# A change to a kernel

A Trainium2 kernel in raw Bass. Each change is traced through the code before it is run; then its result is given, and at the end why.

## The inputs

From the reference program:

~~~python
kernel_name = 'mk_gnn_preln_d1_gnn_r8_6d69e6'
~~~

The reference program's inputs, by name, type and shape:

~~~text
x: float32 [6250, 64]
src: int32 [200000]
dst: int32 [200000]
edge_attr_8: float32 [200000, 8]
L0_gnn_pp_W1: float32 [64, 64]
L0_gnn_pp_b1: float32 [64]
L0_gnn_pp_W2: float32 [64, 64]
L0_gnn_pp_b2: float32 [64]
L0_gnn_pi_W1: float32 [128, 64]
L0_gnn_pi_b1: float32 [64]
L0_gnn_pi_W2: float32 [64, 64]
L0_gnn_pi_b2: float32 [64]
L0_gnn_pi_W3: float32 [64, 512]
L0_gnn_ii_W1: float32 [64, 64]
L0_gnn_ii_b1: float32 [64]
L0_gnn_ii_W2: float32 [64, 64]
L0_gnn_ii_b2: float32 [64]
~~~

## The kernel

This version passes the check below. Parts that the changes do not touch are left out, as marked.

~~~python
from contextlib import ExitStack
import numpy as np
import concourse.bass as bass
from concourse import mybir
def program(nc, x, src, dst, edge_attr, pp_W1, pp_b1, pp_W2, pp_b2, pi_W1, pi_b1, pi_W2, pi_b2, pi_W3,
            ii_W1, ii_b1, ii_W2, ii_b2, out, u_tab, v_tab, loc_tab):
    f32, i32, u32, bf16 = mybir.dt.float32, mybir.dt.int32, mybir.dt.uint32, mybir.dt.bfloat16
    ALU, ACT, AX = mybir.AluOpType, mybir.ActivationFunctionType, mybir.AxisListType
    N, D = x.shape
    E, NB = edge_attr.shape
    P = 128
    EPS = 1e-5
    NPP = 50
    NP = N // NPP
    PAIRS = NPP // 2
    CHUNKS = [(q, min(4, PAIRS - q)) for q in range(0, PAIRS, 4)]
    HALVES = [(q, min(2, PAIRS - q)) for q in range(0, PAIRS, 2)]
    HPC = 2
    TILES = 4
    GE = P * TILES
    UN = 4
    NG = -(-E // (GE * UN)) * UN
    ITERS = NG // UN
    FULL = E // GE
    PART = (E - FULL * GE) // TILES
    RB = 4
    RQ = NG // RB
    W = 64
    BW = 512
    NBLK = -(-N // BW)
    F = NB * D
    FC = F // P
    NBT = TILES * NB
    QT = P // TILES
    PASSES = [1, 4, ITERS // 2]
    AHEAD = 2
    CUTS = [0, UN * PASSES[1] + AHEAD, UN * PASSES[2] + AHEAD, FULL]
    assert NP * NPP == N and RQ * RB == NG and RQ <= P and PART * TILES + FULL * GE == E and F == FC * P
    assert 3 * NB <= QT and 2 * D == P and 2 * W == P
    ctx = ExitStack()
    with ctx:
        def sb(name, shape, dt=f32):
            return ctx.enter_context(nc.sbuf_tensor(name, shape, dt))
        def sem(name):
            return ctx.enter_context(nc.semaphore(name))
        def sems(name, n):
            return [sem(f"{name}{i}") for i in range(n)]
        x_sb = sb("x_sb", [NP, NPP * D])
        basis = sb("basis", [P, (NG + 2) * NBT])
        src_e = sb("src_e", [P, (NG + UN) * TILES], i32)
        dst_e = sb("dst_e", [P, NG * TILES])
        loc_e = sb("loc_e", [P, NG * TILES])
        base_row = sb("base_row", [1, NG], i32)
# ... lines 54 to 56 left out
        iota_f = sb("iota_f", [P, BW])
        iota_i = sb("iota_i", [P, 2], i32)
        iota_p = sb("iota_p", [P, 1])
        iota_8 = sb("iota_8", [P, 1])
        spread = sb("spread", [P, NB, D], bf16)
        g_sb = sb("g_sb", [P, FC, D])
        w_out = sb("w_out", [D + 1, D])
        z_bias = sb("z_bias", [P, 1])
        s_bias = sb("s_bias", [P, 1])
# ... lines 66 to 68 left out
        u_rows = sb("u_rows", [P, UN, TILES, D])
# ... lines 70 to 80 left out
        tt_sb = sb("tt_sb", [P, 2, 2 * P])
# ... lines 82 to 91 left out
        wt = sb("wt", [D, 3, D])
        a12 = sb("a12", [D, 2, D])
        w3t = sb("w3t", [D, F])
# ... lines 95 to 97 left out
        uvw = sb("uvw", [P, 2, P])
        stats = sb("stats", [NP, 6, NPP])
        h_t = sb("h_t", [P, 2, 4 * NP])
        a_t = sb("a_t", [P, 2, 4 * NP])
        u_out = sb("u_out", [NP, 2, 4, D])
        v_parts = sb("v_parts", [NP, 2, 4, 3, D], bf16)
        v_rest = sb("v_rest", [NP, 2, 4, D])
        rowst = sb("rowst", [RQ, 4, RB])
        span1 = sb("span1", [1, 1])
        base_f = sb("base_f", [1, NG])
        ones1 = sb("ones1", [1, P])
        loc_rows = sb("loc_rows", [RQ, RB, TILES, P], bf16)
        src_rows = sb("src_rows", [RQ, RB, GE])
        dst_rows = sb("dst_rows", [RQ, RB, GE])
        src_raw = src_rows[:, :, :].bitcast(i32)
        dst_raw = dst_rows[:, :, :].bitcast(i32)
        dst_cut = st_sb[0:RQ, :, :]
        node_area = o_sb[0:NP, :, :, :].rearrange("p a c e -> p (a c e)")
        xn = node_area[:, 0:NPP * D].rearrange("p (i d) -> p i d", d=D)
        bn = node_area[:, NPP * D:NPP * (D + 6)].rearrange("p (i s) -> p i s", s=6)
        hot_blk = o_sb[:, 1, :, :]
        spread_ps = ctx.enter_context(nc.psum_tensor("spread_ps", [P, TILES, FC * P], f32))
        bank = [spread_ps[:, i, :] for i in range(TILES)] + [
            ctx.enter_context(nc.psum_tensor(f"bank{i}", [P, 512], f32))[:, :] for i in range(TILES, 8)]
# ... lines 122 to 126 left out
        weights_in = sem("weights_in")
        padded = sem("padded")
        zeroed = sem("zeroed")
        consts = sem("consts")
        rows_in = sem("rows_in")
        rows_f = sem("rows_f")
        basis_in = sems("basis_in", 3)
        ln = sem("ln")
        sq_done = sem("sq_done")
        normed_v = sem("normed_v")
        prep = sem("prep")
        wprep_pe = sem("wprep_pe")
        wprep_dve = sem("wprep_dve")
        ht_ps_ready = sem("ht_ps_ready")
        ht_ready = sem("ht_ready")
        a_ps_ready = sem("a_ps_ready")
        a_ready = sem("a_ready")
        uv_ps_ready = sem("uv_ps_ready")
        v_first = sem("v_first")
        v_rested = sem("v_rested")
        uv_ready = sem("uv_ready")
        v_split = sem("v_split")
        tables_out = sems("tables_out", 2)
        loc_out = sem("loc_out")
        cols_ps = sem("cols_ps")
        cols_read = sem("cols_read")
        flag_ready = sem("flag_ready")
        held = sem("held")
        idx_ready = sems("idx_ready", UN)
        u_in = sems("u_in", UN)
# ... lines 157 to 173 left out
        tt_ready = sems("tt_ready", UN)
        t_ps_ready = sems("t_ps_ready", UN)
# ... lines 176 to 197 left out
        def slot(u, lag):
            return (u - lag) % UN
        def count(it, u, lag):
            return it + 2 + (u - lag) // UN
        def dma_count(it, u, lag):
            return it + 1 + (u - lag) // UN
        def has(u, lag, first, last):
            return (not first or u >= lag) and (not last or u < lag)
        N_TAB = [16 * len(HALVES[i::2]) * 2 for i in range(2)]
        N_WEIGHT_DMAS = 17
        @block.sync
        def _(sp):
# ... lines 210 to 219 left out
                             idx[FULL * GE:E].rearrange("(q e) -> q e", q=1)).then_inc(rows_in, 16)
            bv = basis[:, :].rearrange("p (g f) -> p g f", f=NBT)
            def load_basis(k):
                lo, hi = CUTS[k:k + 2]
                sp.dma_start(bv[:, lo:hi, :], edge_attr[lo * GE:hi * GE, :].rearrange(
                    "(g p j) b -> p g (j b)", p=P, j=TILES)).then_inc(basis_in[k], 16)
            load_basis(0)
            sp.wait_ge(prep, 9)
            sp.dma_start(loc_tab.rearrange("(b q) e -> q b e", b=RB),
                         loc_rows[:, :, :, :].rearrange("q b j p -> q b (j p)")).then_inc(loc_out, 16)
            u_v = u_tab.rearrange("(p i) d -> p i d", i=NPP)
            v_v = v_tab.rearrange("(p i) w d -> p i (w d)", i=NPP)
            for h, (q0, n) in enumerate(HALVES):
                sp.wait_ge(uv_ready, h + 1)
                sp.dma_start(u_v[:, 2 * q0:2 * (q0 + n), :], u_out[:, h % 2, 0:2 * n, :]).then_inc(
                    tables_out[h % 2], 16)
                sp.wait_ge(v_split, h + 1)
                sp.dma_start(v_v[:, 2 * q0:2 * (q0 + n), :],
                             v_parts[:, h % 2, 0:2 * n, :, :].rearrange("p i w d -> p i (w d)")
                             ).then_inc(tables_out[h % 2], 16)
            sp.wait_ge(tables_out[0], N_TAB[0])
            sp.wait_ge(tables_out[1], N_TAB[1])
            sp.wait_ge(loc_out, 16)
            sp.wait_ge(cols_read, 2 * TILES + 3)
            sp.wait_ge(flag_ready, 1)
            is_fast = sp.value_load(fast[0:1, 0:1], min_val=0, max_val=1)
            def body(it, first, last):
                for u in range(UN):
                    if has(u, 0, first, last):
                        start = sp.value_load(base_row[0:1, bass.ds(it * UN + u, 1)], min_val=0, max_val=N - W)
                        if not first:
                            sp.wait_ge(hot_t_ready[u], count(it, u, UN))
                        sp.dma_start(loc_bc[:, u, :], loc_tab[bass.ds(it * UN + u, 1), :].to_broadcast(
                            [P, GE])).then_inc(loc_in[u], 16)
                        if not first:
                            sp.wait_ge(vt_ready[u], count(it, u, UN))
                        sp.dma_start(v_win[0:W, u, :, :], v_tab[bass.ds(start, W), 0:2, :]).then_inc(v_in[u], 16)
                        sp.dma_start(v_win[W:P, u, 0, :], v_tab[bass.ds(start, W), 2, :]).then_inc(v_in[u], 16)
            with sp.If(is_fast):
                body(0, True, False)
                load_basis(1)
                load_basis(2)
                sp.dma_start(bv[0:PART, FULL, :], edge_attr[FULL * GE:E, :].rearrange(
                    "(p j) b -> p (j b)", j=TILES)).then_inc(basis_in[2], 16)
                with sp.Fori(1, ITERS) as it:
                    body(it, False, False)
            with sp.Else():
                load_basis(1)
                load_basis(2)
                sp.dma_start(bv[0:PART, FULL, :], edge_attr[FULL * GE:E, :].rearrange(
                    "(p j) b -> p (j b)", j=TILES)).then_inc(basis_in[2], 16)
            ov = out.rearrange("(p i) d -> p (i d)", i=NPP)
            half = 24 * D
            sp.wait_ge(y_ready, 3)
# ... lines 274 to 278 left out
        def _(pool):
# ... lines 280 to 289 left out
            nc.gpsimd.memset(uvw[:], 0.0)
            nc.gpsimd.iota(iota_i[:, 0:1], pattern=[[0, 1]], base=0, channel_multiplier=1)
            pool.drain().then_inc(consts, 1)
            nc.gpsimd.iota(iota_f[:], pattern=[[1, BW]], base=0, channel_multiplier=0,
                           allow_small_or_imprecise_dtypes=True)
            nc.gpsimd.memset(v_win[:], 0.0)
            nc.gpsimd.memset(b_parts[:], 0.0)
            nc.gpsimd.memset(t_sb[:], 1.0)
            nc.gpsimd.memset(src_e[:, NG * TILES:], 0)
            nc.gpsimd.memset(acc[:], 0.0)
            pool.drain().then_inc(consts, 1)
            pool.wait_ge(tables_out[0], N_TAB[0])
            pool.wait_ge(tables_out[1], N_TAB[1])
            pool.wait_ge(flag_ready, 1)
            is_fast = pool.value_load(fast[0:1, 0:1], min_val=0, max_val=1)
            def body(it, first, last):
                for u in range(UN):
                    if has(u, 0, first, last):
                        pool.wait_ge(idx_ready[u], dma_count(it, u, 0))
                        if not first:
                            pool.wait_ge(ut_ps_ready[u], count(it, u, UN))
                        pool.sem_inc(held, 1)
                        for j in range(TILES):
                            pool.indirect_dma_start(
                                out=u_rows[:, u, j, :], out_offset=None, in_=u_tab[:, :],
                                in_offset=bass.IndirectOffsetOnAxis(ap=idx_u[:, u, j:j + 1].bitcast(u32), axis=0),
                            ).then_inc(u_in[u], 16)
# ... lines 317 to 335 left out
        def _(act):
# ... lines 337 to 346 left out
            act.wait_ge(padded, 1)
            act.dma_start(w1[0:D, 0:D], pp_W1).then_inc(weights_in, 16)
            act.dma_start(w1[D:P, D:P], pp_W1).then_inc(weights_in, 16)
            act.wait_ge(rows_in, 96)
            nc.scalar.copy(dst_rows[:, :, :], dst_raw).then_inc(rows_f, 1)
            act.wait_ge(ln, 5)
            nc.scalar.activation(stats[:, 4, :], stats[:, 3, :], ACT.Sqrt).then_inc(sq_done, 1)
            nc.scalar.copy(src_rows[:, :, :], src_raw).then_inc(rows_f, 1)
            def u_v_rows(h):
                n = HALVES[h][1]
                uv = bank[3 + h % 2][0:NP, 0:n * 4 * D].rearrange("p (i w d) -> p i w d", w=2, d=D)
                act.wait_ge(uv_ps_ready, h + 1)
                if h >= 2:
                    act.wait_ge(tables_out[h % 2], 32 * (h // 2))
                nc.scalar.copy(v_parts[:, h % 2, 0:2 * n, 0, :], uv[:, :, 1, :]).then_inc(v_first, 1)
                nc.scalar.copy(u_out[:, h % 2, 0:2 * n, :], uv[:, :, 0, :]).then_inc(uv_ready, 1)
            def v_second(h):
                n = HALVES[h][1]
                act.wait_ge(v_rested, h + 1)
                nc.scalar.copy(v_parts[:, h % 2, 0:2 * n, 2, :], v_rest[:, h % 2, 0:2 * n, :]).then_inc(v_first, 1)
            for c in range(len(CHUNKS) + 2):
                if c < len(CHUNKS):
                    n = CHUNKS[c][1] * NP
# ... lines 370 to 384 left out
                        u_v_rows(h)
                        if h >= 1:
                            v_second(h - 1)
            v_second(len(HALVES) - 1)
            act.wait_ge(consts, 3)
            act.wait_ge(flag_ready, 1)
            act.wait_ge(wprep_dve, 6)
            is_fast = act.value_load(fast[0:1, 0:1], min_val=0, max_val=1)
            def tanh_z(r):
                return nc.scalar.activation(tt_sb[:, r, :], z_ps, ACT.Tanh, bias=z_bias[:, 0:1])
# ... lines 395 to 405 left out
            def body(it, first, last):
                for u in range(UN):
                    if has(u, 0, first, last):
                        act.wait_ge(bt_ps_ready[u], count(it, u, 0))
                        if has(u, 2, first, False):
                            act.wait_ge(spread_ready[slot(u, 2)], count(it, u, 2))
                        nc.scalar.copy(bt_sb[:, u % 2, :], bt_ps).then_inc(bt_ready[u], 1)
                        nc.scalar.copy(idx_u[:, u, :], src_e[:, bass.ds(((it + 1) * UN + u) * TILES, TILES)]
                                       ).then_inc(idx_ready[u], 1)
                        if has(u, 2, first, False):
                            act.wait_ge(s2_ready[slot(u, 2)], count(it, u, 2))
                        copy_st(ut_sb[:, u % 2, :]).then_inc(ut_ready[u], 1)
                    if has(u, 2, first, last):
                        k = slot(u, 2)
                        act.wait_ge(z_ready[k], count(it, u, 2))
                        if has(u, 4, first, False):
                            act.wait_ge(t_ps_ready[slot(u, 4)], count(it, u, 4))
                        tanh_z(k % 2).then_inc(tt_ready[k], 1)
                        act.wait_ge(t_ps_ready[k], count(it, u, 2))
                        if has(u, 4, first, False):
                            act.wait_ge(seg_ready[slot(u, 4)], count(it, u, 4))
                        copy_t(k % 2).then_inc(t_ready[k], 1)
# ... lines 428 to 446 left out
        def _(dve):
# ... lines 448 to 475 left out
                    last = nc.vector.tensor_scalar(xn[:, i, :], x3[:, i, :], stats[:, 0, i:i + 1],
                                                   stats[:, 5, i:i + 1], ALU.subtract, ALU.mult)
                last.then_inc(normed_v, 1)
            dve.wait_ge(wprep_pe, 1)
            nc.vector.tensor_copy(wt[:].rearrange("p a d -> p (a d)"), bank[6][0:D, 0:3 * D])
            nc.vector.tensor_copy(w3t[:], bank[7][0:D, :]).then_inc(wprep_dve, 1)
            dve.wait_ge(wprep_pe, 2)
            nc.vector.tensor_copy(a12[:].rearrange("p a d -> p (a d)"), bank[6][0:D, 0:2 * D]).then_inc(wprep_dve, 1)
            dve.wait_ge(wprep_pe, 3)
            nc.vector.tensor_copy(uvw[0:D, 0, :], bank[6][0:D, 128:128 + P])
            nc.vector.tensor_copy(uvw[D:P, 1, :], bank[6][D:P, 128:128 + P]).then_inc(wprep_dve, 1)
            nc.vector.tensor_copy(s_bias[:], bank[6][:, 0:1]).then_inc(wprep_dve, 1)
            nc.vector.tensor_copy(g_sb[:].rearrange("p c d -> p (c d)"), bank[7][:, 0:FC * D]).then_inc(wprep_dve, 1)
            dve.wait_ge(ln, 7)
            dve.wait_ge(consts, 3)
            nc.vector.tensor_scalar(spread[:], iota_f[:, 0:NB].unsqueeze(2).to_broadcast([P, NB, D]), iota_8[:, 0:1], None, ALU.is_equal).then_inc(wprep_dve, 1)
            def split_v(halves):
                for h in halves:
                    n = HALVES[h][1]
                    uv = bank[3 + h % 2][0:NP, 0:n * 4 * D].rearrange("p (i w d) -> p i w d", w=2, d=D)
                    r, parts = v_rest[:, h % 2, 0:2 * n, :], v_parts[:, h % 2, 0:2 * n]
                    dve.wait_ge(v_first, 2 * h + 1)
                    dve.wait_ge(uv_ready, h + 1)
                    nc.vector.tensor_tensor(r, uv[:, :, 1, :], parts[:, :, 0, :], ALU.subtract).then_inc(v_rested, 1)
            def finish_v(halves):
                for h in halves:
                    n = HALVES[h][1]
                    r, parts = v_rest[:, h % 2, 0:2 * n, :], v_parts[:, h % 2, 0:2 * n]
                    dve.wait_ge(v_first, min(2 * h + 3, 2 * len(HALVES)))
                    nc.vector.tensor_tensor(parts[:, :, 1, :], r, parts[:, :, 2, :], ALU.subtract).then_inc(v_split, 1)
            dve.wait_ge(rows_f, 1)
            nc.vector.tensor_reduce(out=rowst[:, 0, :], in_=dst_rows[:], axis=AX.X, op=ALU.min).then_inc(prep, 1)
            nc.vector.scalar_tensor_tensor(out=dst_cut, in0=dst_rows[:], scalar=float(N), in1=dst_rows[:],
                                           op0=ALU.is_lt, op1=ALU.mult).then_inc(prep, 1)
            dve.wait_ge(prep, 2)
            nc.vector.tensor_reduce(out=rowst[:, 1, :], in_=dst_cut, axis=AX.X, op=ALU.max).then_inc(prep, 1)
            nc.vector.tensor_scalar(rowst[:, 2, :], rowst[:, 0, :], float(N - W), None, ALU.min).then_inc(prep, 1)
            dve.wait_ge(prep, 4)
            nc.vector.tensor_tensor(rowst[:, 3, :], rowst[:, 1, :], rowst[:, 2, :], ALU.subtract).then_inc(prep, 1)
            for b in range(RB):
                nc.vector.tensor_scalar(loc_rows[:, b, :, :], dst_rows[:, b, :].rearrange("q (p j) -> q j p", j=TILES),
                                        rowst[:, 2, b:b + 1], None, ALU.subtract).then_inc(prep, 1)
            sv = src_e[:, 0:NG * TILES].rearrange("p (g j) -> p g j", j=TILES)
            dv = dst_e[:, :].rearrange("p (g j) -> p g j", j=TILES)
            for h in range(len(HALVES)):
                split_v([h])
                if h >= 1:
                    finish_v([h - 1])
            finish_v([len(HALVES) - 1])
            for k in range(2 * TILES):
                dve.wait_ge(cols_ps, k + 1)
                dest = (sv if k < TILES else dv)[:, :, k % TILES]
                nc.vector.tensor_copy(dest, bank[6 + k % 2][:, 0:NG]).then_inc(cols_read, 1)
            dve.wait_ge(cols_ps, 2 * TILES + 1)
            nc.vector.tensor_reduce(out=span1[:, 0:1], in_=bank[6][0:1, 0:NG], axis=AX.X,
                                    op=ALU.max).then_inc(cols_read, 1)
            nc.vector.tensor_copy(base_f[:], bank[7][0:1, 0:NG]).then_inc(cols_read, 1)
            dve.wait_ge(cols_read, 2 * TILES + 1)
            nc.vector.tensor_scalar(fast[:], span1[:, 0:1], float(W), None, ALU.is_lt).then_inc(flag_ready, 1)
            nc.vector.tensor_copy(base_row[:], bank[7][0:1, 0:NG]).then_inc(cols_read, 1)
            dve.wait_ge(consts, 3)
            dve.wait_ge(flag_ready, 1)
            is_fast = dve.value_load(fast[0:1, 0:1], min_val=0, max_val=1)
            def window_destinations():
                dve.wait_ge(cols_ps, 2 * TILES + 2)
                nc.vector.tensor_tensor(loc_e[:, :].rearrange("p (g j) -> p g j", j=TILES), dv,
                                        bank[6][:, 0:NG].unsqueeze(2).to_broadcast([P, NG, TILES]),
                                        ALU.subtract).then_inc(cols_read, 1)
                dve.wait_ge(cols_read, 2 * TILES + 4)
            def products(r):
                return nc.vector.tensor_tensor(
                    o_sb[:, r, :, :].rearrange("p c (j e) -> p j c e", j=TILES),
# ... lines 548 to 554 left out
            def split_first(n, s, used):
                parts, _ = split_views(s)
                if used is not None:
                    dve.wait_ge(bt_ps_ready[s + 1], used)
                nc.vector.tensor_copy(parts[:, :, :, 0:NB], split_values(n)).then_inc(part1[s], 1)
            def split_rest(n, s, made):
                parts, left = split_views(s)
                dve.wait_ge(part1[s], made)
                nc.vector.tensor_tensor(left, split_values(n), parts[:, :, :, 0:NB], ALU.subtract
                                        ).then_inc(rest[s], 1)
            def split_second(s, made):
                parts, left = split_views(s)
                dve.wait_ge(rest[s], made)
                nc.vector.tensor_copy(parts[:, :, :, NB:2 * NB], left).then_inc(part2[s], 1)
            def split_third(s, made):
                parts, left = split_views(s)
                dve.wait_ge(part2[s], made)
                nc.vector.tensor_tensor(parts[:, :, :, 2 * NB:3 * NB], left, parts[:, :, :, NB:2 * NB],
                                        ALU.subtract).then_inc(part3[s], 1)
# ... lines 574 to 624 left out
            with dve.If(is_fast):
# ... lines 626 to 629 left out
                    nc.vector.tensor_copy(idx_u[:, k, :], src_e[:, k * TILES:(k + 1) * TILES]
                                          ).then_inc(idx_ready[k], 1)
                window_destinations()
                dve.wait_ge(basis_in[0], 16)
                split_first(0, 0, None)
                split_rest(0, 0, 2)
                split_second(0, 2)
                split_third(0, 2)
                body(0, True, False)
                for k in range(3):
                    if k:
                        dve.wait_ge(basis_in[k], 16 * k)
                    with dve.Fori(PASSES[k], (PASSES + [ITERS])[k + 1]) as it:
                        body(it, False, False)
                body(ITERS, False, True)
                for k in range(UN):
                    dve.wait_ge(acc_done[k], ITERS + 1)
            with dve.Else():
                window_destinations()
                for k in range(3):
                    dve.wait_ge(basis_in[k], 16 * max(k, 1))
                dve.sem_inc(g_seg, 1)
                with dve.Fori(0, NG) as g:
                    nc.vector.tensor_copy(idx_u[:, 0, :], src_e[:, bass.ds(g * TILES, TILES)])
# ... lines 654 to 696 left out
        def _(pe):
            TWICE = (slice(0, D), slice(D, P))
# ... lines 699 to 703 left out
                last = nc.tensor.transpose(bank[7][0:D, b * D:(b + 1) * D],
                                           w3[:].rearrange("k (c b) -> k b c", b=NB)[:, b, :], ident[0:D, 0:D])
            last.then_inc(wprep_pe, 1)
            pe.wait_ge(wprep_dve, 1)
            for k in range(2):
                last = nc.tensor.matmul(bank[6][0:D, k * D:(k + 1) * D], wt[:, 1 + k, :], p2[:], start=True,
                                        stop=True)
            last.then_inc(wprep_pe, 1)
            for c in range(FC):
                nc.tensor.matmul(bank[7][:, c * D:(c + 1) * D], w3t[:, c * P:(c + 1) * P], iw1[:], start=True,
                                 stop=True)
            pe.wait_ge(wprep_dve, 2)
            for half in TWICE:
                const = bank[6][half, 0:1]
                nc.tensor.matmul(const, a12[:, 0, :], b2col[:], start=True, stop=False)
# ... lines 719 to 723 left out
            last.then_inc(wprep_pe, 1)
            def columns(k):
                rows = src_rows if k < TILES else dst_rows
                if k >= 2:
                    pe.wait_ge(cols_read, k - 1)
                for b in range(RB):
                    last = nc.tensor.transpose(
                        bank[6 + k % 2][:, b * RQ:(b + 1) * RQ],
                        rows[:, b, :].rearrange("q (p j) -> q j p", j=TILES)[:, k % TILES, :], ident[0:RQ, 0:RQ])
                last.then_inc(cols_ps, 1)
            for c in range(len(CHUNKS) + 2):
# ... lines 735 to 753 left out
                if c >= 2:
                    k = c - 2
                    pe.wait_ge(a_ready, k + 1)
                    pe.wait_ge(wprep_dve, 5)
                    for h in range(HPC * k, min(HPC * (k + 1), len(HALVES))):
                        q0, n = HALVES[h]
                        if h >= 2:
# ... lines 761 to 765 left out
                                                    a_t[:, k % 2, at:at + NP],
                                                    uvw[:].rearrange("p a c -> p (a c)"), start=True, stop=True)
                        last.then_inc(uv_ps_ready, 1)
            pe.wait_ge(rows_f, 2)
            for k in range(2 * TILES):
                columns(k)
            pe.wait_ge(prep, 5)
            pe.wait_ge(cols_read, 2 * TILES)
            for b in range(RB):
                for r, k in ((3, 6), (2, 7)):
                    last = nc.tensor.transpose(bank[k][0:1, b * RQ:(b + 1) * RQ], rowst[:, r, b:b + 1],
                                               ident[0:RQ, 0:RQ])
            last.then_inc(cols_ps, 1)
            pe.wait_ge(cols_read, 2 * TILES + 2)
            nc.tensor.matmul(bank[6][:, 0:NG], ones1[:], base_f[:], start=True, stop=True).then_inc(cols_ps, 1)
            pe.wait_ge(cols_read, 2 * TILES + 4)
            pe.wait_ge(wprep_dve, 6)
            pe.wait_ge(uv_ready, len(HALVES))
            pe.wait_ge(v_split, len(HALVES))
            pe.wait_ge(consts, 3)
# ... lines 786 to 810 left out
            def t_transposes(r):
                for q in range(2):
                    last = nc.tensor.transpose(t_ps[:, q * P:(q + 1) * P], tt_sb[:, r, q * P:(q + 1) * P], ident[:])
                return last
            def body(it, first, last_pass):
                for u in range(UN):
# ... lines 817 to 842 left out
                                last = nc.tensor.matmul(vt_ps[half, :], v_win[:, u, w, :], hot_t[:, u % 2, :],
                                                        start=(w == 0), stop=(w == 1))
                        last.then_inc(vt_ready[u], 1)
                    if has(u, 2, first, last_pass):
                        k = slot(u, 2)
                        pe.wait_ge(tt_ready[k], count(it, u, 2))
                        t_transposes(k % 2).then_inc(t_ps_ready[k], 1)
                    if has(u, 3, first, last_pass):
                        k = slot(u, 3)
                        pe.wait_ge(t_ready[k], count(it, u, 3))
# ... lines 853 to 856 left out
                            last = nc.tensor.matmul(seg_ps, t_sb[:, k % 2, j, :], hot[:, k, j, :],
                                                    start=(j == 0), stop=(j == TILES - 1))
                        last.then_inc(seg_ready[k], 1)
            with pe.If(is_fast):
                for k in range(UN):
                    for s in (vt_ready, ut_ps_ready, bt_ps_ready, spread_ready, z_ready, t_ps_ready, seg_ready):
                        pe.sem_inc(s[k], 1)
# ... lines 864 to 894 left out
NAMES = ["x", "src", "dst", "edge_attr_8"] + ["L0_gnn_" + n for n in (
    "pp_W1", "pp_b1", "pp_W2", "pp_b2", "pi_W1", "pi_b1", "pi_W2", "pi_b2", "pi_W3", "ii_W1", "ii_b1", "ii_W2",
    "ii_b2")]
def kernel(**inputs):
# ... lines 899 to 902 left out
    aps = [nc.dram_tensor(n, arrays[n].shape, mybir.dt.from_np(arrays[n].dtype), kind="ExternalInput").ap()
# ... lines 904 to 906 left out
    out = nc.dram_tensor("out", (n_nodes, d), f32, kind="ExternalOutput").ap()
    u_tab = nc.dram_tensor("u_tab", (n_nodes, d), f32).ap()
    v_tab = nc.dram_tensor("v_tab", (n_nodes, 3, d), mybir.dt.bfloat16).ap()
    loc_tab = nc.dram_tensor("loc_tab", (392, 512), mybir.dt.bfloat16).ap()
# ... lines 911 to 914 left out
~~~

## The check

Each version is built for the chip and then run in the instruction-level simulator with its race detector on. The run must end, and the outputs must be finite and agree with the reference within bounds. A version can fail by a data race, a semaphore race, a deadlock, NaN or inf, wrong values, a read of memory that it has not written, or a refusal by the build. The simulator fills memory that was never written with NaN and refuses most reads of bytes that still belong to an earlier tile.

## Change 1, to the kernel above

~~~diff
--- before.py
+++ after.py
@@ -32,9 +32,11 @@
     FC = F // P
     NBT = TILES * NB
     QT = P // TILES
-    PASSES = [1, 4, ITERS // 2]
     AHEAD = 2
-    CUTS = [0, UN * PASSES[1] + AHEAD, UN * PASSES[2] + AHEAD, FULL]
+    NR = 4
+    EARLY = 4
+    PIECE = -(-FULL // (len(HALVES) + EARLY))
+    PIECES = [(lo, min(lo + PIECE, FULL)) for lo in range(0, FULL, PIECE)]
     assert NP * NPP == N and RQ * RB == NG and RQ <= P and PART * TILES + FULL * GE == E and F == FC * P
     assert 3 * NB <= QT and 2 * D == P and 2 * W == P
     ctx = ExitStack()
@@ -46,7 +48,7 @@
         def sems(name, n):
             return [sem(f"{name}{i}") for i in range(n)]
         x_sb = sb("x_sb", [NP, NPP * D])
-        basis = sb("basis", [P, (NG + 2) * NBT])
+        basis = sb("basis", [P, (NG + AHEAD) * NBT])
         src_e = sb("src_e", [P, (NG + UN) * TILES], i32)
         dst_e = sb("dst_e", [P, NG * TILES])
         loc_e = sb("loc_e", [P, NG * TILES])
@@ -99,9 +101,9 @@
         stats = sb("stats", [NP, 6, NPP])
         h_t = sb("h_t", [P, 2, 4 * NP])
         a_t = sb("a_t", [P, 2, 4 * NP])
-        u_out = sb("u_out", [NP, 2, 4, D])
-        v_parts = sb("v_parts", [NP, 2, 4, 3, D], bf16)
-        v_rest = sb("v_rest", [NP, 2, 4, D])
+        v_parts = sb("v_parts", [NP, NR, 4, 3, D], bf16)
+        u_out = u_rows[0:NP, 0:NR, 0:4, :]
+        v_rest = tt_sb[0:NP, :, :].rearrange("p r (i d) -> p r i d", d=D)
         rowst = sb("rowst", [RQ, 4, RB])
         span1 = sb("span1", [1, 1])
         base_f = sb("base_f", [1, NG])
@@ -115,6 +117,8 @@
         node_area = o_sb[0:NP, :, :, :].rearrange("p a c e -> p (a c e)")
         xn = node_area[:, 0:NPP * D].rearrange("p (i d) -> p i d", d=D)
         bn = node_area[:, NPP * D:NPP * (D + 6)].rearrange("p (i s) -> p i s", s=6)
+        src_gj = src_e[:, 0:NG * TILES].rearrange("p (g j) -> p g j", j=TILES)
+        dst_gj = dst_e[:, :].rearrange("p (g j) -> p g j", j=TILES)
         hot_blk = o_sb[:, 1, :, :]
         spread_ps = ctx.enter_context(nc.psum_tensor("spread_ps", [P, TILES, FC * P], f32))
         bank = [spread_ps[:, i, :] for i in range(TILES)] + [
@@ -130,13 +134,16 @@
         consts = sem("consts")
         rows_in = sem("rows_in")
         rows_f = sem("rows_f")
-        basis_in = sems("basis_in", 3)
+        rows_cut = sem("rows_cut")
+        basis_in = sem("basis_in")
         ln = sem("ln")
         sq_done = sem("sq_done")
         normed_v = sem("normed_v")
         prep = sem("prep")
         wprep_pe = sem("wprep_pe")
-        wprep_dve = sem("wprep_dve")
+        wprep_act = sem("wprep_act")
+        spread_made = sem("spread_made")
+        loc_made = sem("loc_made")
         ht_ps_ready = sem("ht_ps_ready")
         ht_ready = sem("ht_ready")
         a_ps_ready = sem("a_ps_ready")
@@ -146,10 +153,12 @@
         v_rested = sem("v_rested")
         uv_ready = sem("uv_ready")
         v_split = sem("v_split")
-        tables_out = sems("tables_out", 2)
+        tables_out = sems("tables_out", NR)
         loc_out = sem("loc_out")
         cols_ps = sem("cols_ps")
         cols_read = sem("cols_read")
+        starts_ps = sem("starts_ps")
+        starts_read = sem("starts_read")
         flag_ready = sem("flag_ready")
         held = sem("held")
         idx_ready = sems("idx_ready", UN)
@@ -203,7 +212,7 @@
             return it + 1 + (u - lag) // UN
         def has(u, lag, first, last):
             return (not first or u >= lag) and (not last or u < lag)
-        N_TAB = [16 * len(HALVES[i::2]) * 2 for i in range(2)]
+        N_TAB = [16 * len(HALVES[i::NR]) * 2 for i in range(NR)]
         N_WEIGHT_DMAS = 17
         @block.sync
         def _(sp):
@@ -220,27 +229,34 @@
                              idx[FULL * GE:E].rearrange("(q e) -> q e", q=1)).then_inc(rows_in, 16)
             bv = basis[:, :].rearrange("p (g f) -> p g f", f=NBT)
             def load_basis(k):
-                lo, hi = CUTS[k:k + 2]
+                lo, hi = PIECES[k]
                 sp.dma_start(bv[:, lo:hi, :], edge_attr[lo * GE:hi * GE, :].rearrange(
-                    "(g p j) b -> p g (j b)", p=P, j=TILES)).then_inc(basis_in[k], 16)
-            load_basis(0)
-            sp.wait_ge(prep, 9)
-            sp.dma_start(loc_tab.rearrange("(b q) e -> q b e", b=RB),
-                         loc_rows[:, :, :, :].rearrange("q b j p -> q b (j p)")).then_inc(loc_out, 16)
+                    "(g p j) b -> p g (j b)", p=P, j=TILES)).then_inc(basis_in, 16)
+            sp.wait_ge(weights_in, 16 * N_WEIGHT_DMAS)
+            for k in range(EARLY):
+                load_basis(k)
             u_v = u_tab.rearrange("(p i) d -> p i d", i=NPP)
             v_v = v_tab.rearrange("(p i) w d -> p i (w d)", i=NPP)
             for h, (q0, n) in enumerate(HALVES):
                 sp.wait_ge(uv_ready, h + 1)
-                sp.dma_start(u_v[:, 2 * q0:2 * (q0 + n), :], u_out[:, h % 2, 0:2 * n, :]).then_inc(
-                    tables_out[h % 2], 16)
+                sp.dma_start(u_v[:, 2 * q0:2 * (q0 + n), :], u_out[:, h % NR, 0:2 * n, :]).then_inc(
+                    tables_out[h % NR], 16)
                 sp.wait_ge(v_split, h + 1)
                 sp.dma_start(v_v[:, 2 * q0:2 * (q0 + n), :],
-                             v_parts[:, h % 2, 0:2 * n, :, :].rearrange("p i w d -> p i (w d)")
-                             ).then_inc(tables_out[h % 2], 16)
-            sp.wait_ge(tables_out[0], N_TAB[0])
-            sp.wait_ge(tables_out[1], N_TAB[1])
+                             v_parts[:, h % NR, 0:2 * n, :, :].rearrange("p i w d -> p i (w d)")
+                             ).then_inc(tables_out[h % NR], 16)
+                if EARLY + h < len(PIECES):
+                    load_basis(EARLY + h)
+                if h == len(HALVES) // 2:
+                    sp.wait_ge(loc_made, 1)
+                    sp.dma_start(loc_tab.rearrange("(b q) e -> q b e", b=RB),
+                                 loc_rows[:, :, :, :].rearrange("q b j p -> q b (j p)")).then_inc(loc_out, 16)
+            sp.dma_start(bv[0:PART, FULL, :], edge_attr[FULL * GE:E, :].rearrange(
+                "(p j) b -> p (j b)", j=TILES)).then_inc(basis_in, 16)
+            for i in range(NR):
+                sp.wait_ge(tables_out[i], N_TAB[i])
             sp.wait_ge(loc_out, 16)
-            sp.wait_ge(cols_read, 2 * TILES + 3)
+            sp.wait_ge(starts_read, 3)
             sp.wait_ge(flag_ready, 1)
             is_fast = sp.value_load(fast[0:1, 0:1], min_val=0, max_val=1)
             def body(it, first, last):
@@ -257,17 +273,8 @@
                         sp.dma_start(v_win[W:P, u, 0, :], v_tab[bass.ds(start, W), 2, :]).then_inc(v_in[u], 16)
             with sp.If(is_fast):
                 body(0, True, False)
-                load_basis(1)
-                load_basis(2)
-                sp.dma_start(bv[0:PART, FULL, :], edge_attr[FULL * GE:E, :].rearrange(
-                    "(p j) b -> p (j b)", j=TILES)).then_inc(basis_in[2], 16)
                 with sp.Fori(1, ITERS) as it:
                     body(it, False, False)
-            with sp.Else():
-                load_basis(1)
-                load_basis(2)
-                sp.dma_start(bv[0:PART, FULL, :], edge_attr[FULL * GE:E, :].rearrange(
-                    "(p j) b -> p (j b)", j=TILES)).then_inc(basis_in[2], 16)
             ov = out.rearrange("(p i) d -> p (i d)", i=NPP)
             half = 24 * D
             sp.wait_ge(y_ready, 3)
@@ -290,6 +297,13 @@
             nc.gpsimd.memset(uvw[:], 0.0)
             nc.gpsimd.iota(iota_i[:, 0:1], pattern=[[0, 1]], base=0, channel_multiplier=1)
             pool.drain().then_inc(consts, 1)
+            pool.wait_ge(rows_in, 96)
+            nc.gpsimd.tensor_copy(dst_rows[:, :, :], dst_raw).then_inc(rows_f, 1)
+            pool.wait_ge(rows_f, 1)
+            nc.gpsimd.tensor_scalar(dst_cut, dst_rows[:, :, :], float(N), None, ALU.is_lt).then_inc(rows_cut, 1)
+            pool.wait_ge(rows_cut, 1)
+            nc.gpsimd.tensor_tensor(dst_cut, dst_cut, dst_rows[:, :, :], ALU.mult).then_inc(rows_cut, 1)
+            nc.gpsimd.tensor_copy(src_rows[:, :, :], src_raw).then_inc(rows_f, 1)
             nc.gpsimd.iota(iota_f[:], pattern=[[1, BW]], base=0, channel_multiplier=0,
                            allow_small_or_imprecise_dtypes=True)
             nc.gpsimd.memset(v_win[:], 0.0)
@@ -298,8 +312,13 @@
             nc.gpsimd.memset(src_e[:, NG * TILES:], 0)
             nc.gpsimd.memset(acc[:], 0.0)
             pool.drain().then_inc(consts, 1)
-            pool.wait_ge(tables_out[0], N_TAB[0])
-            pool.wait_ge(tables_out[1], N_TAB[1])
+            pool.wait_ge(prep, 2)
+            for b in range(RB):
+                nc.gpsimd.tensor_scalar(loc_rows[:, b, :, :], dst_rows[:, b, :].rearrange("q (p j) -> q j p", j=TILES),
+                                        rowst[:, 2, b:b + 1], None, ALU.subtract)
+            pool.drain().then_inc(loc_made, 1)
+            for i in range(NR):
+                pool.wait_ge(tables_out[i], N_TAB[i])
             pool.wait_ge(flag_ready, 1)
             is_fast = pool.value_load(fast[0:1, 0:1], min_val=0, max_val=1)
             def body(it, first, last):
@@ -347,23 +366,30 @@
             act.wait_ge(padded, 1)
             act.dma_start(w1[0:D, 0:D], pp_W1).then_inc(weights_in, 16)
             act.dma_start(w1[D:P, D:P], pp_W1).then_inc(weights_in, 16)
-            act.wait_ge(rows_in, 96)
-            nc.scalar.copy(dst_rows[:, :, :], dst_raw).then_inc(rows_f, 1)
             act.wait_ge(ln, 5)
             nc.scalar.activation(stats[:, 4, :], stats[:, 3, :], ACT.Sqrt).then_inc(sq_done, 1)
-            nc.scalar.copy(src_rows[:, :, :], src_raw).then_inc(rows_f, 1)
+            act.wait_ge(wprep_pe, 1)
+            nc.scalar.copy(wt[:].rearrange("p a d -> p (a d)"), bank[6][0:D, 0:3 * D])
+            nc.scalar.copy(w3t[:], bank[7][0:D, :]).then_inc(wprep_act, 1)
+            act.wait_ge(wprep_pe, 2)
+            nc.scalar.copy(a12[:].rearrange("p a d -> p (a d)"), bank[6][0:D, 0:2 * D]).then_inc(wprep_act, 1)
+            act.wait_ge(wprep_pe, 3)
+            nc.scalar.copy(uvw[0:D, 0, :], bank[6][0:D, 128:128 + P])
+            nc.scalar.copy(uvw[D:P, 1, :], bank[6][D:P, 128:128 + P])
+            nc.scalar.copy(s_bias[:], bank[6][:, 0:1])
+            nc.scalar.copy(g_sb[:].rearrange("p c d -> p (c d)"), bank[7][:, 0:FC * D]).then_inc(wprep_act, 1)
             def u_v_rows(h):
                 n = HALVES[h][1]
                 uv = bank[3 + h % 2][0:NP, 0:n * 4 * D].rearrange("p (i w d) -> p i w d", w=2, d=D)
                 act.wait_ge(uv_ps_ready, h + 1)
-                if h >= 2:
-                    act.wait_ge(tables_out[h % 2], 32 * (h // 2))
-                nc.scalar.copy(v_parts[:, h % 2, 0:2 * n, 0, :], uv[:, :, 1, :]).then_inc(v_first, 1)
-                nc.scalar.copy(u_out[:, h % 2, 0:2 * n, :], uv[:, :, 0, :]).then_inc(uv_ready, 1)
+                if h >= NR:
+                    act.wait_ge(tables_out[h % NR], 32 * (h // NR))
+                nc.scalar.copy(v_parts[:, h % NR, 0:2 * n, 0, :], uv[:, :, 1, :]).then_inc(v_first, 1)
+                nc.scalar.copy(u_out[:, h % NR, 0:2 * n, :], uv[:, :, 0, :]).then_inc(uv_ready, 1)
             def v_second(h):
                 n = HALVES[h][1]
                 act.wait_ge(v_rested, h + 1)
-                nc.scalar.copy(v_parts[:, h % 2, 0:2 * n, 2, :], v_rest[:, h % 2, 0:2 * n, :]).then_inc(v_first, 1)
+                nc.scalar.copy(v_parts[:, h % NR, 0:2 * n, 2, :], v_rest[:, h % 2, 0:2 * n, :]).then_inc(v_first, 1)
             for c in range(len(CHUNKS) + 2):
                 if c < len(CHUNKS):
                     n = CHUNKS[c][1] * NP
@@ -385,10 +411,13 @@
                         u_v_rows(h)
                         if h >= 1:
                             v_second(h - 1)
+                    for k in range(2 * (c - 2), min(2 * (c - 1), 2 * TILES)):
+                        act.wait_ge(cols_ps, k + 1)
+                        dest = (src_gj if k < TILES else dst_gj)[:, :, k % TILES]
+                        nc.scalar.copy(dest, bank[6 + k % 2][:, 0:NG]).then_inc(cols_read, 1)
             v_second(len(HALVES) - 1)
             act.wait_ge(consts, 3)
             act.wait_ge(flag_ready, 1)
-            act.wait_ge(wprep_dve, 6)
             is_fast = act.value_load(fast[0:1, 0:1], min_val=0, max_val=1)
             def tanh_z(r):
                 return nc.scalar.activation(tt_sb[:, r, :], z_ps, ACT.Tanh, bias=z_bias[:, 0:1])
@@ -476,72 +505,54 @@
                     last = nc.vector.tensor_scalar(xn[:, i, :], x3[:, i, :], stats[:, 0, i:i + 1],
                                                    stats[:, 5, i:i + 1], ALU.subtract, ALU.mult)
                 last.then_inc(normed_v, 1)
-            dve.wait_ge(wprep_pe, 1)
-            nc.vector.tensor_copy(wt[:].rearrange("p a d -> p (a d)"), bank[6][0:D, 0:3 * D])
-            nc.vector.tensor_copy(w3t[:], bank[7][0:D, :]).then_inc(wprep_dve, 1)
-            dve.wait_ge(wprep_pe, 2)
-            nc.vector.tensor_copy(a12[:].rearrange("p a d -> p (a d)"), bank[6][0:D, 0:2 * D]).then_inc(wprep_dve, 1)
-            dve.wait_ge(wprep_pe, 3)
-            nc.vector.tensor_copy(uvw[0:D, 0, :], bank[6][0:D, 128:128 + P])
-            nc.vector.tensor_copy(uvw[D:P, 1, :], bank[6][D:P, 128:128 + P]).then_inc(wprep_dve, 1)
-            nc.vector.tensor_copy(s_bias[:], bank[6][:, 0:1]).then_inc(wprep_dve, 1)
-            nc.vector.tensor_copy(g_sb[:].rearrange("p c d -> p (c d)"), bank[7][:, 0:FC * D]).then_inc(wprep_dve, 1)
             dve.wait_ge(ln, 7)
             dve.wait_ge(consts, 3)
-            nc.vector.tensor_scalar(spread[:], iota_f[:, 0:NB].unsqueeze(2).to_broadcast([P, NB, D]), iota_8[:, 0:1], None, ALU.is_equal).then_inc(wprep_dve, 1)
+            nc.vector.tensor_scalar(spread[:], iota_f[:, 0:NB].unsqueeze(2).to_broadcast([P, NB, D]),
+                                    iota_8[:, 0:1], None, ALU.is_equal).then_inc(spread_made, 1)
             def split_v(halves):
                 for h in halves:
                     n = HALVES[h][1]
                     uv = bank[3 + h % 2][0:NP, 0:n * 4 * D].rearrange("p (i w d) -> p i w d", w=2, d=D)
-                    r, parts = v_rest[:, h % 2, 0:2 * n, :], v_parts[:, h % 2, 0:2 * n]
+                    r, parts = v_rest[:, h % 2, 0:2 * n, :], v_parts[:, h % NR, 0:2 * n]
                     dve.wait_ge(v_first, 2 * h + 1)
                     dve.wait_ge(uv_ready, h + 1)
                     nc.vector.tensor_tensor(r, uv[:, :, 1, :], parts[:, :, 0, :], ALU.subtract).then_inc(v_rested, 1)
             def finish_v(halves):
                 for h in halves:
                     n = HALVES[h][1]
-                    r, parts = v_rest[:, h % 2, 0:2 * n, :], v_parts[:, h % 2, 0:2 * n]
+                    r, parts = v_rest[:, h % 2, 0:2 * n, :], v_parts[:, h % NR, 0:2 * n]
                     dve.wait_ge(v_first, min(2 * h + 3, 2 * len(HALVES)))
                     nc.vector.tensor_tensor(parts[:, :, 1, :], r, parts[:, :, 2, :], ALU.subtract).then_inc(v_split, 1)
             dve.wait_ge(rows_f, 1)
             nc.vector.tensor_reduce(out=rowst[:, 0, :], in_=dst_rows[:], axis=AX.X, op=ALU.min).then_inc(prep, 1)
-            nc.vector.scalar_tensor_tensor(out=dst_cut, in0=dst_rows[:], scalar=float(N), in1=dst_rows[:],
-                                           op0=ALU.is_lt, op1=ALU.mult).then_inc(prep, 1)
-            dve.wait_ge(prep, 2)
+            dve.wait_ge(prep, 1)
+            nc.vector.tensor_scalar(rowst[:, 2, :], rowst[:, 0, :], float(N - W), None, ALU.min).then_inc(prep, 1)
+            dve.wait_ge(rows_cut, 2)
             nc.vector.tensor_reduce(out=rowst[:, 1, :], in_=dst_cut, axis=AX.X, op=ALU.max).then_inc(prep, 1)
-            nc.vector.tensor_scalar(rowst[:, 2, :], rowst[:, 0, :], float(N - W), None, ALU.min).then_inc(prep, 1)
-            dve.wait_ge(prep, 4)
+            dve.wait_ge(prep, 3)
             nc.vector.tensor_tensor(rowst[:, 3, :], rowst[:, 1, :], rowst[:, 2, :], ALU.subtract).then_inc(prep, 1)
-            for b in range(RB):
-                nc.vector.tensor_scalar(loc_rows[:, b, :, :], dst_rows[:, b, :].rearrange("q (p j) -> q j p", j=TILES),
-                                        rowst[:, 2, b:b + 1], None, ALU.subtract).then_inc(prep, 1)
-            sv = src_e[:, 0:NG * TILES].rearrange("p (g j) -> p g j", j=TILES)
-            dv = dst_e[:, :].rearrange("p (g j) -> p g j", j=TILES)
             for h in range(len(HALVES)):
                 split_v([h])
                 if h >= 1:
                     finish_v([h - 1])
             finish_v([len(HALVES) - 1])
-            for k in range(2 * TILES):
-                dve.wait_ge(cols_ps, k + 1)
-                dest = (sv if k < TILES else dv)[:, :, k % TILES]
-                nc.vector.tensor_copy(dest, bank[6 + k % 2][:, 0:NG]).then_inc(cols_read, 1)
-            dve.wait_ge(cols_ps, 2 * TILES + 1)
+            dve.wait_ge(starts_ps, 1)
             nc.vector.tensor_reduce(out=span1[:, 0:1], in_=bank[6][0:1, 0:NG], axis=AX.X,
-                                    op=ALU.max).then_inc(cols_read, 1)
-            nc.vector.tensor_copy(base_f[:], bank[7][0:1, 0:NG]).then_inc(cols_read, 1)
-            dve.wait_ge(cols_read, 2 * TILES + 1)
+                                    op=ALU.max).then_inc(starts_read, 1)
+            nc.vector.tensor_copy(base_f[:], bank[7][0:1, 0:NG]).then_inc(starts_read, 1)
+            dve.wait_ge(starts_read, 1)
             nc.vector.tensor_scalar(fast[:], span1[:, 0:1], float(W), None, ALU.is_lt).then_inc(flag_ready, 1)
-            nc.vector.tensor_copy(base_row[:], bank[7][0:1, 0:NG]).then_inc(cols_read, 1)
+            nc.vector.tensor_copy(base_row[:], bank[7][0:1, 0:NG]).then_inc(starts_read, 1)
             dve.wait_ge(consts, 3)
             dve.wait_ge(flag_ready, 1)
+            dve.wait_ge(cols_read, 2 * TILES)
             is_fast = dve.value_load(fast[0:1, 0:1], min_val=0, max_val=1)
             def window_destinations():
-                dve.wait_ge(cols_ps, 2 * TILES + 2)
-                nc.vector.tensor_tensor(loc_e[:, :].rearrange("p (g j) -> p g j", j=TILES), dv,
+                dve.wait_ge(starts_ps, 2)
+                nc.vector.tensor_tensor(loc_e[:, :].rearrange("p (g j) -> p g j", j=TILES), dst_gj,
                                         bank[6][:, 0:NG].unsqueeze(2).to_broadcast([P, NG, TILES]),
-                                        ALU.subtract).then_inc(cols_read, 1)
-                dve.wait_ge(cols_read, 2 * TILES + 4)
+                                        ALU.subtract).then_inc(starts_read, 1)
+                dve.wait_ge(starts_read, 4)
             def products(r):
                 return nc.vector.tensor_tensor(
                     o_sb[:, r, :, :].rearrange("p c (j e) -> p j c e", j=TILES),
@@ -630,24 +641,20 @@
                     nc.vector.tensor_copy(idx_u[:, k, :], src_e[:, k * TILES:(k + 1) * TILES]
                                           ).then_inc(idx_ready[k], 1)
                 window_destinations()
-                dve.wait_ge(basis_in[0], 16)
+                dve.wait_ge(basis_in, 16 * (len(PIECES) + 1))
                 split_first(0, 0, None)
                 split_rest(0, 0, 2)
                 split_second(0, 2)
                 split_third(0, 2)
                 body(0, True, False)
-                for k in range(3):
-                    if k:
-                        dve.wait_ge(basis_in[k], 16 * k)
-                    with dve.Fori(PASSES[k], (PASSES + [ITERS])[k + 1]) as it:
-                        body(it, False, False)
+                with dve.Fori(1, ITERS) as it:
+                    body(it, False, False)
                 body(ITERS, False, True)
                 for k in range(UN):
                     dve.wait_ge(acc_done[k], ITERS + 1)
             with dve.Else():
                 window_destinations()
-                for k in range(3):
-                    dve.wait_ge(basis_in[k], 16 * max(k, 1))
+                dve.wait_ge(basis_in, 16 * (len(PIECES) + 1))
                 dve.sem_inc(g_seg, 1)
                 with dve.Fori(0, NG) as g:
                     nc.vector.tensor_copy(idx_u[:, 0, :], src_e[:, bass.ds(g * TILES, TILES)])
@@ -704,7 +711,7 @@
                 last = nc.tensor.transpose(bank[7][0:D, b * D:(b + 1) * D],
                                            w3[:].rearrange("k (c b) -> k b c", b=NB)[:, b, :], ident[0:D, 0:D])
             last.then_inc(wprep_pe, 1)
-            pe.wait_ge(wprep_dve, 1)
+            pe.wait_ge(wprep_act, 1)
             for k in range(2):
                 last = nc.tensor.matmul(bank[6][0:D, k * D:(k + 1) * D], wt[:, 1 + k, :], p2[:], start=True,
                                         stop=True)
@@ -712,7 +719,7 @@
             for c in range(FC):
                 nc.tensor.matmul(bank[7][:, c * D:(c + 1) * D], w3t[:, c * P:(c + 1) * P], iw1[:], start=True,
                                  stop=True)
-            pe.wait_ge(wprep_dve, 2)
+            pe.wait_ge(wprep_act, 2)
             for half in TWICE:
                 const = bank[6][half, 0:1]
                 nc.tensor.matmul(const, a12[:, 0, :], b2col[:], start=True, stop=False)
@@ -724,6 +731,7 @@
             last.then_inc(wprep_pe, 1)
             def columns(k):
                 rows = src_rows if k < TILES else dst_rows
+                pe.wait_ge(rows_f, 2)
                 if k >= 2:
                     pe.wait_ge(cols_read, k - 1)
                 for b in range(RB):
@@ -754,7 +762,7 @@
                 if c >= 2:
                     k = c - 2
                     pe.wait_ge(a_ready, k + 1)
-                    pe.wait_ge(wprep_dve, 5)
+                    pe.wait_ge(wprep_act, 3)
                     for h in range(HPC * k, min(HPC * (k + 1), len(HALVES))):
                         q0, n = HALVES[h]
                         if h >= 2:
@@ -766,20 +774,19 @@
                                                     a_t[:, k % 2, at:at + NP],
                                                     uvw[:].rearrange("p a c -> p (a c)"), start=True, stop=True)
                         last.then_inc(uv_ps_ready, 1)
-            pe.wait_ge(rows_f, 2)
-            for k in range(2 * TILES):
-                columns(k)
-            pe.wait_ge(prep, 5)
+                    for k in range(2 * (c - 2), min(2 * (c - 1), 2 * TILES)):
+                        columns(k)
+            pe.wait_ge(prep, 4)
             pe.wait_ge(cols_read, 2 * TILES)
             for b in range(RB):
                 for r, k in ((3, 6), (2, 7)):
                     last = nc.tensor.transpose(bank[k][0:1, b * RQ:(b + 1) * RQ], rowst[:, r, b:b + 1],
                                                ident[0:RQ, 0:RQ])
-            last.then_inc(cols_ps, 1)
-            pe.wait_ge(cols_read, 2 * TILES + 2)
-            nc.tensor.matmul(bank[6][:, 0:NG], ones1[:], base_f[:], start=True, stop=True).then_inc(cols_ps, 1)
-            pe.wait_ge(cols_read, 2 * TILES + 4)
-            pe.wait_ge(wprep_dve, 6)
+            last.then_inc(starts_ps, 1)
+            pe.wait_ge(starts_read, 2)
+            nc.tensor.matmul(bank[6][:, 0:NG], ones1[:], base_f[:], start=True, stop=True).then_inc(starts_ps, 1)
+            pe.wait_ge(starts_read, 4)
+            pe.wait_ge(spread_made, 1)
             pe.wait_ge(uv_ready, len(HALVES))
             pe.wait_ge(v_split, len(HALVES))
             pe.wait_ge(consts, 3)
@@ -843,10 +850,6 @@
                                 last = nc.tensor.matmul(vt_ps[half, :], v_win[:, u, w, :], hot_t[:, u % 2, :],
                                                         start=(w == 0), stop=(w == 1))
                         last.then_inc(vt_ready[u], 1)
-                    if has(u, 2, first, last_pass):
-                        k = slot(u, 2)
-                        pe.wait_ge(tt_ready[k], count(it, u, 2))
-                        t_transposes(k % 2).then_inc(t_ps_ready[k], 1)
                     if has(u, 3, first, last_pass):
                         k = slot(u, 3)
                         pe.wait_ge(t_ready[k], count(it, u, 3))
@@ -857,6 +860,10 @@
                             last = nc.tensor.matmul(seg_ps, t_sb[:, k % 2, j, :], hot[:, k, j, :],
                                                     start=(j == 0), stop=(j == TILES - 1))
                         last.then_inc(seg_ready[k], 1)
+                    if has(u, 2, first, last_pass):
+                        k = slot(u, 2)
+                        pe.wait_ge(tt_ready[k], count(it, u, 2))
+                        t_transposes(k % 2).then_inc(t_ps_ready[k], 1)
             with pe.If(is_fast):
                 for k in range(UN):
                     for s in (vt_ready, ut_ps_ready, bt_ps_ready, spread_ready, z_ready, t_ps_ready, seg_ready):
~~~

### Trace

1. Hunks in order.
 - Constants: PASSES and CUTS go; NR=4, EARLY=4, PIECE and PIECES arrive.
 - Buffers: `v_parts` has four slots; `u_out` becomes a view of `u_rows`, `v_rest` a view of `tt_sb`.
 - Semaphores: one `basis_in`, four `tables_out`; new `rows_cut`, `wprep_act`, `spread_made`, `loc_made`, `starts_ps`, `starts_read`.
 - SP: basis pieces and the `loc_tab` store move into the halves loop.
 - Pool: takes the row conversions, `dst_cut` and `loc_rows`.
 - ACT: takes the weight evacuations and the column reads of banks 6 and 7.
 - DVE: loses those; `prep` is renumbered.
 - PE: columns are interleaved in the chunk loop; in `body` the lag-3 segment matmuls precede the lag-2 transposes.

2. Sizes. `loc_tab` has 392 rows, so NG=392, RQ=98, ITERS=98. E=200000 fits (FULL=390, PART=80). NPP=50 gives PAIRS=25, 7 CHUNKS and 13 HALVES. PIECE=ceil(390/17)=23 and there are 17 pieces, the last 368..390. Four are early and h=0..12 loads 4..16, so all are loaded. With the tail there are 18 DMAs, and both DVE paths wait for `16 * (len(PIECES) + 1)` = 288. That is the full total, so no partial count can meet it.

3. Space. D=64. `v_parts` grows from 3072 to 6144 bytes per partition; `u_out` and `v_rest` free 2048 each. The total shrinks by 1024 bytes.

4. Does `u_out` in `u_rows` clash with the gathers? Pool waits for all four `N_TAB` values before its first gather: slot 0 has halves 0,4,8,12 (128), the others 3 each (96). Those totals mean every store from `u_out` has landed. Slots 0..3 and rows 0..3 fit [UN, TILES]. Closed.

5. Does `v_rest` in `tt_sb` clash with `tanh_z`? 256 columns split as i=4, d=64. The last reader is `finish_v(12)`, which makes `v_split` 13. PE waits `v_split` 13 before its If, and ACT's tanh waits `z_ready` from PE. `v_second(12)` is earlier on ACT, and its completion is inside the `v_first` 26 that `finish_v(12)` waits for.

6. Slot reuse. `u_v_rows(4)` waits `tables_out[0]` 32, both stores of half 0; h=8 waits 64; h=12 waits 96. The next store on a slot is issued only after that half's `uv_ready`, so no later increment can fill the count. For progress: the store of half 0 needs `v_split` 1, which needs `v_first` 3, made by `u_v_rows(1)` and `v_second(0)`; none of these needs half 4. The `v_rest` slots keep their two-deep protocol: `split_v(h)` waits `v_first` 2h+1, which includes `v_second(h-1)`.

7. Pool rows. `rows_in` 96, then copy dst (`rows_f` 1), wait, is_lt (`rows_cut` 1), wait, multiply (`rows_cut` 2), copy src (`rows_f` 2). Each Pool read of a Pool result has a wait. All operands are SBUF, integers convert within fp32. DVE reads `dst_rows` after `rows_f` 1 and `dst_cut` after `rows_cut` 2. `st_sb` is now written earlier than before; an earlier hidden use of `st_sb` cannot be seen.

8. `prep`: min 1, clamp 2, max 3, difference 4. Pool waits 2 before reading `rowst[:, 2]`; PE waits 4. The four `loc_rows` ops end in `pool.drain().then_inc(loc_made, 1)`, and SP waits for it at h=6. Cycle? Pool needs only DVE's `prep` 2, which DVE reaches after `consts` 3; Pool gives `consts` 3 before its `prep` wait. No cycle.

9. Columns. The range gives c=2: 0,1; c=3: 2,3; c=4: 4,5; c=5: 6,7; c=6: range(8,8); c=7,8: empty. ACT runs the same ranges. `columns(2)` waits `cols_read` 1, made by ACT at c=2 after halves 0 and 1 and `v_second(0)`, which needs DVE's `split_v(0)` only. `columns(7)` waits 6. Each bank is rewritten after its earlier reader. Could `ht` or `a` work use banks 6 or 7? Those lines are hidden. In the passing version c=0 and 1 ran with no printed wait on DVE's reads of banks 6 and 7, which suggests that they use others.

10. Starts. PE waits `cols_read` 8, then writes row 0 of both banks. `starts_read`: span 1, `base_f` 2, `base_row` 3, `loc_e` 4. PE rewrites bank 6 after 2, when the bank 6 reduce is done; bank 7 is left for `base_row`. SP waits 3. DVE waits `cols_read` 8 before using `src_e` and `dst_gj`. ACT's own `src_e` reads follow `flag_ready`, which follows `cols_read` 8.

11. Weights on ACT. `wprep_act` 1 covers `wt` and `w3t`, 2 `a12`, 3 `uvw`, `s_bias`, `g_sb`; PE waits 1, 2, 3 at the old places. ACT is a strict FIFO by the Trainium skill's PSUM page. The removed `wprep_dve` 6 wait on ACT is covered: PE's `wprep_act` 3 wait precedes `uv_ps_ready`, which ACT waits for.

12. Is Pool's `memset(uvw)` ordered before ACT's two copies into `uvw`? That memset is covered by the following `consts` drain. ACT prints no `consts` wait before the copies; its waits are `padded` 1, `ln` 5 and `wprep_pe` 1, 2, 3. PE's early transposes use `ident`; if that is built from `iota_i` after the same drain, the chain closes. The builder of `ident` and lines 337-346 and 448-475 are hidden, so nothing printed shows a fault or a full closure.

13. Basis tail. The PART store goes into group FULL, whose other partitions need zeros from a hidden fill. SP has waited `v_split` 13, after DVE's `consts` 3, so a Pool fill before that drain is ordered. The early pieces stop below FULL. SP's `weights_in` 272 wait depends on DMAs that do not need SP's later work.

14. PE `body`. At step u the segment matmuls wait `t_ready` of u-3, which ACT makes in its step u-1 after PE's transposes of step u-1. At u=3, first pass: segment of slot 0 needs the transposes of step 2, already issued. The transposes of slot 1 then follow, after a `t_ready` wait showing that `t_ps` was read. In the last pass (u<3 and u<2) the same holds. Previously ACT's `copy_t` could overlap the segment matmuls, so `t_ps` and `seg_ps` are in different banks. No cycle.

15. Every printed count and alias closes. The riskiest new access is ACT's write of `uvw` against Pool's memset, with ordering resting on hidden `ident` code; next is the early `dst_cut` in `st_sb`. The riskiest new alias, `u_out` in `u_rows`, is closed by `pool.wait_ge(tables_out[i], N_TAB[i])`. The forecast is a pass, with a data race as the likeliest alternative.

Verdict before the run: it passes the check (chance of passing: 68 in 100).

### Result

The version failed with a data race.

~~~text
RaceCondition: Single-core race (core 0)
WRITE(tt_sb) without proper synchronization with prior op READ(tt_sb) which is DVE instruction #121, but this WRITE is only synchronized with DVE instructions through #120.
Prior Instruction I-1103 : DVE TensorTensor wait:S[v_first]>=3 out=[dt.bfloat16@v_parts_set+64:[[3072, 125], [192, 4], [1, 64]]] in=[dt.float32@tt_sb_set:[[512, 125], [1, 256]], dt.bfloat16@v_parts_set+128:[[3072, 125], [192, 4], [1, 64]]] op=AluOpType.subtract  update:S[v_split]++1
Current Instruction I-1106 : DVE TensorTensor wait:S[uv_ready]>=3 out=[dt.float32@tt_sb_set:[[512, 125], [1, 256]]] in=[dt.float32@spread_ps_set+1600:[[2048, 125], [128, 4], [1, 64]], dt.bfloat16@v_parts_set+1536:[[3072, 125], [192, 4], [1, 64]]] op=AluOpType.subtract  update:S[v_rested]++1
~~~

## Trying a fix

Both instructions named by the message are on DVE. I-1103 is `finish_v(0)`, reading `v_rest` slot 0, now in `tt_sb`; I-1106 is `split_v(2)`, overwriting it. DVE issues `split_v(1)`, `finish_v(0)`, `split_v(2)`. For h=2, `v_first` 5 includes `v_second(1)`, which waits for `split_v(1)`, #120, but nothing waits for `finish_v(0)`, #121. Step 6 overlooks this reader. Before the change, `u_v_rows(2)` waited for `tables_out[0]` 32; the store of `v_parts` half 0 needed `v_split` 1, hence `finish_v(0)`. Setting `NR` to 4 moves that wait to h=4, while `v_rest` stays two deep. A repair must order `split_v(h)` after `finish_v(h-2)`: `v_split` h-1. Four `v_rest` slots do not fit `tt_sb`; going back to two store slots would undo the purpose.

~~~diff
--- before.py
+++ after.py
@@ -515,4 +515,6 @@
                     uv = bank[3 + h % 2][0:NP, 0:n * 4 * D].rearrange("p (i w d) -> p i w d", w=2, d=D)
                     r, parts = v_rest[:, h % 2, 0:2 * n, :], v_parts[:, h % NR, 0:2 * n]
+                    if h >= 2:
+                        dve.wait_ge(v_split, h - 1)
                     dve.wait_ge(v_first, 2 * h + 1)
                     dve.wait_ge(uv_ready, h + 1)
~~~

At `split_v(h)`, DVE has issued exactly `finish_v(0)` to `finish_v(h-2)`, so `v_split` h-1 names all of them and covers both slots. The producer precedes the wait on the same engine, so no cycle arises, and no count or buffer changes. `v_parts` and `u_out` keep their `NR`-deep waits. The remaining risk is a later fault that this race hid, in the columns, the `u_rows` gathers or PE's reordered body; the printed waits there appear to close. Chance of passing: 80 in 100.

The patched version passed the check.

The run confirms that the `v_split` wait closes the reported race and that no later fault shows in the check; the patched version was not run on a chip. The patch cures the fault and keeps the four `v_parts` and `u_out` slots. It gives up only the freedom of `split_v(h)` to start before `finish_v(h-2)` completes. A separate `NR`-deep `v_rest` is another place to mend only if other buffers give up space: it takes 4096 bytes per partition, more than this kernel leaves free.

## Why change 1 failed

The deciding rule comes from the message: for the race detector, DVE issue order alone does not order a write after an earlier DVE read of the same bytes. Chip harm is unclear: the Trainium skill's VectorE page measures stale same-engine reads after writes, a different case, and its PSUM page calls the queue strict FIFO.

The trace in hindsight. Step 6 went wrong: "The `v_rest` slots keep their two-deep protocol". It checked only the ACT side, `v_second`, and left out `finish_v(h-2)`, which reads the same slot as `r`. Step 5 had already named `finish_v` as the last reader of `v_rest`. Step 6 listed the store waits from h=4 on, but did not ask what the old `h >= 2` wait had protected besides the stored buffers.

Step 11 overstated its closure: the old `wprep_dve` 6 was the `spread` increment, which `wprep_act` 3 does not cover; PE's `pe.wait_ge(spread_made, 1)` does. Step 12's open question about `uvw` is no fault that the check reports, since the patched version keeps those lines and passes. Step 15's "Every printed count and alias closes" was false for the same reason as step 6: the reuse of `v_rest` inside `tt_sb` was open in printed code, and its list of risks left it out.

To carry over. When one ring is deepened and its reuse wait moves with it, list every other buffer still on the old depth, and for each find the waits, direct or through other engines, that order the next write after all readers of the slot, same-engine readers included.
